# Quantised gated feed-forward, cross-attention and mixture-of-experts transformer block

A Trainium2 kernel in raw Bass, and a series of changes to it. Each change is traced through the code, then its result is given.

The kernel normalises 512 tokens in four tiles, runs a quantised gated feed-forward layer over 33 weight chunks, then cross-attention and an expert layer. Each engine has its own printed program, and named semaphores such as `w_lo`, `k_rs` and `o_hi` order them. Most matrix operands are split into a high part, written by the scalar engine, and a low remainder, written by the vector or Pool engine. The 16 key units pass from `k_square` through `k_mean`, `k_pow` and `k_high` to `k_low`, interleaved with the feed-forward work. The feed-forward product goes from `out_int` through `out_high` and `out_low` to the tensor engine's `down` products.

## The inputs

The reference program's inputs, by name, type and shape:

~~~text
x: float32 [2, 256, 512]
ctx_4096: float32 [2, 512, 512]
mask_1x1xSxS2_ff0: float32 [1, 1, 256, 512]
L0_xattn_x1_scale: float32 [1]
L0_xattn_x1_zp: float32 [1]
L0_xattn_x2_scale: float32 [1]
L0_xattn_x2_zp: float32 [1]
L0_ffn_w_gate: float32 [1376, 512]
L0_ffn_w_up: float32 [1376, 512]
L0_ffn_w_down: float32 [512, 1376]
L1_xattn_q_proj_w: float32 [4096, 512]
L1_xattn_k_proj_w: float32 [1024, 512]
L1_xattn_v_proj_w: float32 [1024, 512]
L1_xattn_o_proj_w: float32 [512, 4096]
L1_xattn_q_norm_w: float32 [128]
L1_xattn_k_norm_w: float32 [128]
L1_ffn_router_w: float32 [512, 16]
L1_ffn_router_b: float32 [16]
L1_ffn_router_bias: float32 [16]
L1_ffn_ew1: float32 [16, 512, 128]
L1_ffn_eb1: float32 [16, 128]
L1_ffn_ew2: float32 [16, 512, 128]
L1_ffn_eb2: float32 [16, 128]
L1_ffn_ew3: float32 [16, 128, 512]
L1_ffn_eb3: float32 [16, 512]
L1_ffn_sw1: float32 [512, 256]
L1_ffn_sb1: float32 [256]
L1_ffn_sw2: float32 [512, 256]
L1_ffn_sb2: float32 [256]
L1_ffn_sw3: float32 [256, 512]
L1_ffn_sb3: float32 [512]
~~~

## The kernel

This version passes the check below. Parts that the changes do not touch are left out, as marked.

~~~python
import concourse.bass as bass
from concourse import mybir
from contextlib import ExitStack
F32 = mybir.dt.float32
F16 = mybir.dt.float16
BF16 = mybir.dt.bfloat16
I32 = mybir.dt.int32
U16 = mybir.dt.uint16
ALU = mybir.AluOpType
ACT = mybir.ActivationFunctionType
AX = mybir.AxisListType
P = 128
B, SQ, D = 2, 256, 512
SKV = 512
TOK, KV = B * SQ, B * SKV
NT = TOK // P
KD = D // P
MT = KV // P
F = 1376
FT = (F + P - 1) // P
QB = 32
NCH = 3 * FT
H, HK, DH = 32, 8, 128
R = H // HK
NE, NS, INTER = 16, 2, 128
EX = NE + NS
EPS = 1e-5
MAGIC = 12582912.0
QMAX = 65535.0
TINY = 1e-12
SX = 16.0
SW = 64.0
SXW = SX * SW
SINT = 2.0 ** -8
SP = 1024.0
RAW = 4
LATE = 5
KB = 4
KW = 4
WS = FT
ER = 3
SC = 6
class Chain:
    def __init__(self, eng, sem):
        self.eng, self.sem, self.n, self.k = eng, sem, 0, 0
    def mark(self, ins):
        ins.then_inc(self.sem, 1)
        self.n, self.k = self.n + 1, self.k + 1
        return self.n
    def link(self, ins):
        self.eng.wait_ge(self.sem, self.mark(ins))
    def wait(self, value):
        self.eng.wait_ge(self.sem, value)
    def loop(self, lo, hi, per, body):
        base, k = self.n, self.k
        with self.eng.Fori(lo, hi) as i:
            self.n = base + (i - lo) * per
            body(i)
            assert self.k - k == per, (self.k - k, per)
        self.n = base + (hi - lo) * per
def expert_at(e):
    if not isinstance(e, int):
        return e + 1
    return 0 if e == 0 else 1 if e == EX - 1 else e + 1
def plain_loop(eng, lo, hi, body):
    with eng.Fori(lo, hi) as i:
        body(i)
def wait_apart(eng, sem, value, there):
    if not isinstance(value, int):
        eng.compute_val(value)
        eng.wait_ge(*there)
    eng.wait_ge(sem, value)
def block_kernel(nc, x, ctx, ctx_t, quant_par, ident_in, ffn_w, kv_w, mask, norm_w, wq, wo,
                 router_w, router_b, moe_w, moe_b, moe_b3, tri_in, out):
    es = ExitStack()
    with es:
        arena = es.enter_context(nc.sbuf_tensor("arena", [P, 204 * 256], F32))
        def carve(kib, shape, dtype=F32):
            n = 1
            for s in shape:
                n *= s
            words = n if dtype in (F32, I32) else n // 2
            start = int(kib * 256)
            v = arena[:, start:start + words]
# ... lines 85 to 150 left out
        def small(name, shape, dtype=F32):
            return es.enter_context(nc.sbuf_tensor(name, [P] + list(shape), dtype))
# ... lines 153 to 180 left out
        def one(v, i):
            return v[:, bass.ds(i, 1)].squeeze(1) if not isinstance(i, int) else v[:, i]
        def cols(v, a, n):
            return v[:, bass.ds(a, n)]
        ps = es.enter_context(nc.psum_tensor("ps", [P, 8, 512], F32))
        def bank(i):
            return one(ps, i)
        def hidden_bank(n, k):
            return bank(k + (KB if n == 0 else 0))
        def key_bank(u):
            return bank((0, 4, 5, 6)[u % KB])
        def quarters(v):
            return v.rearrange("p (a b) -> p a b", a=4)
        names = set()
        def sem(name):
            assert name not in names
            names.add(name)
            return es.enter_context(nc.semaphore(name))
# ... lines 199 to 218 left out
        f_ps, f_cp = sem("f_ps"), sem("f_cp")
        u_q, g_dq, s_y, gs_done = sem("u_q"), sem("g_dq"), sem("s_y"), sem("gs_done")
        p_int, p_done = sem("p_int"), sem("p_done")
        o_int, o_hi, o_lo, d_ps = sem("o_int"), sem("o_hi"), sem("o_lo"), sem("d_ps")
# ... lines 223 to 239 left out
        def _(sp):
# ... lines 241 to 245 left out
            def sp_wait(s, value):
                wait_apart(sp, s, value, (in_x, 16))
# ... lines 248 to 253 left out
            def kw_load(c):
                if c >= 1:
                    sp.wait_ge(kw_lo, KD * c)
                sp.dma_start(kw_raw, kv_w[(c + 2) % KW]).then_inc(in_kw, 16)
# ... lines 258 to 261 left out
            kw_load(2)
            plain_loop(sp, RAW, FT + 5, ring)
            kw_load(3)
            plain_loop(sp, FT + 5, NCH, ring)
            def turn_k(u):
                c, m = u // MT, u % MT
                sp.wait_ge(k_lo, u + 1)
                sp.dma_start_transpose(kt[:, 2 * R * c:2 * R * (c + 1), m * P:(m + 1) * P],
                                       ks[:, u % 2].rearrange("p a b -> p (a b)")).then_inc(k_tr[u % 2], 16)
# ... lines 271 to 284 left out
            def load_q(g):
                sp_wait(aw_lo, g * 8 - 4)
                src = wq[g] if isinstance(g, int) else wq[bass.ds(g, 1)].squeeze(0)
                sp.dma_start(aq_raw[:, 0], src).then_inc(in_aq, 16)
            def load_o(g):
                sp_wait(aw_lo, g * 8)
                src = wo[g] if isinstance(g, int) else wo[bass.ds(g, 1)].squeeze(0)
                sp.dma_start(ao_raw[:, 0], src).then_inc(in_ao, 16)
            def turn_p(j, s):
# ... lines 294 to 300 left out
            def load_experts(e):
                if e >= 1:
                    sp.wait_ge(in_me, 16 * e)
                sp.dma_start(me_raw[:, e], moe_w[expert_at(e)]).then_inc(in_me, 16)
# ... lines 305 to 327 left out
            load_o(3)
            plain_loop(sp, 2, HK - 2, four_turns)
            four_turns(HK - 2, False)
            for st in range(1, 4):
                turn_p(HK - 1, st)
            def expert_weights(e):
                sp_wait(in_me, e * 16)
                sp_wait(m_lo_out, e - ER + 1)
                w = expert_at(e)
                src = moe_w[w] if isinstance(w, int) else moe_w[bass.ds(w, 1)].squeeze(0)
                sp.dma_start(one(me_raw, e % ER), src).then_inc(in_me, 16)
            plain_loop(sp, ER, EX - 1, expert_weights)
            expert_weights(EX - 1)
            for t in range(NT):
# ... lines 342 to 345 left out
        def _(g):
# ... lines 347 to 350 left out
            def rstd(k, lo=0, hi=NT):
                g.wait_ge(var_ready, k + 1)
                g.tensor_tensor(rs[:, lo:hi], ve[:, lo:hi], nh[:, lo:hi], ALU.pow).then_inc(rstd_ready, 1)
            rstd(0)
            def ct_low(k):
                g.wait_ge(ct_hi, k + 1)
                g.tensor_tensor(ct[1][:, k], ctx_t_raw[:, k], ct[0][:, k], ALU.subtract).then_inc(ct_lo, 1)
            def kw_scale(c, k):
                if k == 0:
                    g.wait_ge(in_kw, 16 * (c + 1))
                g.tensor_scalar(kw_raw[:, k], kw_raw[:, k], SW, 1.0, ALU.mult, ALU.mult).then_inc(kw_sc, 1)
            def kw_low(c, k):
                g.wait_ge(kw_hi, KD * c + k + 1)
                g.tensor_tensor(kw[1][:, c % 2, k * D:(k + 1) * D], kw_raw[:, k], kw[0][:, c % 2, k * D:(k + 1) * D],
                                ALU.subtract).then_inc(kw_lo, 1)
            def kw_split(c):
                for k in range(KD):
                    kw_scale(c, k)
                for k in range(KD):
                    kw_low(c, k)
            def divide(n):
                g.wait_ge(w_inv, n + 1)
                v = one(raw, n % RAW).rearrange("p (a b) -> p a b", b=QB)
                s = one(dsi, n % SC).unsqueeze(2).broadcast_to([P, D // QB, QB])
                g.tensor_tensor(v, v, s, ALU.mult).then_inc(w_div, 1)
            def scale_back(n):
# ... lines 377 to 381 left out
                g.tensor_tensor(deq[n % 2].rearrange("p (a b) -> p a b", b=QB), v, s, ALU.mult).then_inc(w_deq, 1)
            def weights(n):
                scale_back(n)
                if n + 2 < NCH:
                    divide(n + 2)
            def v_low(u):
                g.wait_ge(v_cp, u + 1)
                c, m = u // MT, u % MT
                g.tensor_tensor(cols(vv[1][:, m], c * D, D), vf[c][:, u % 2], cols(vv[0][:, m], c * D, D),
                                ALU.subtract).then_inc(v_lo, 1)
            def k_pow(u):
                g.wait_ge(k_ms, u + 1)
                if u >= 2:
                    g.wait_ge(k_nm, u - 1)
                g.tensor_tensor(rk[:, u % 2], ss[:, u % 2], nh[:, 0:R], ALU.pow).then_inc(k_rs, 1)
            def k_low(u):
                g.wait_ge(k_hi, u + 1)
                g.tensor_tensor(ks[:, u % 2, :, DH:2 * DH], quarters(kn0[:, 0]), ks[:, u % 2, :, 0:DH],
                                ALU.subtract).then_inc(k_lo, 1)
# ... lines 401 to 428 left out
            divide(3)
            weights(2)
            for k in range(KD):
                kw_scale(2, k)
                if k < KD - 1:
                    weights(3 + k)
            for j in range(1, 5):
                weights(2 * j + 4)
                kw_low(2, j - 1)
                weights(2 * j + 5)
                v_low(MT + j)
            for j in range(3):
                weights(2 * j + 14)
                weights(2 * j + 15)
                v_low(MT + 5 + j)
            for k in range(KD):
                if k < 3:
                    weights(20 + k)
                kw_scale(3, k)
            assert 20 + 3 == 2 * FT + 1
            weights(2 * FT + 1)
            weights(2 * FT + 2)
            for k in range(KD):
                kw_low(3, k)
            for i in range(2, FT - 1):
                weights(2 * FT + 1 + i)
                u = i // 2 - 2
                if i % 2 == 0 and u >= 0:
                    k_pow(u)
                    if u >= 1:
# ... lines 459 to 477 left out
            def hidden_rstd(t):
                g.wait_ge(h_var, t + 1)
                g.tensor_tensor(rs[:, t:t + 1], ve[:, t:t + 1], nh[:, t:t + 1], ALU.pow).then_inc(h_rs, 1)
# ... lines 481 to 486 left out
            def q_pow(u):
                g.wait_ge(a_ms, u + 1)
                g.tensor_tensor(rk[:, 0], ss[:, 0], nh[:, 0:R], ALU.pow).then_inc(a_rs, 1)
            def attention_step(j, s, split=True):
                u = 4 * j + s
                if split:
                    attention_split(j + 1, (s - 1) // 2, (s - 1) % 2, lambda: q_pow(u + 1))
                elif u + 1 < HK * NT:
                    q_pow(u + 1)
# ... lines 496 to 508 left out
            def low_in(e, q):
                g.wait_ge(m_hi_in, e + 1)
                g.tensor_tensor(me[1][:, q, 0:2 * D], one(me_raw, e % ER)[:, 0:2 * D], me[0][:, q, 0:2 * D],
                                ALU.subtract).then_inc(m_lo_in, 1)
            def low_out(e, q):
                g.wait_ge(m_hi_out, e + 1)
                g.tensor_tensor(me[1][:, q, 2 * D:3 * D], one(me_raw, e % ER)[:, 2 * D:3 * D],
                                me[0][:, q, 2 * D:3 * D], ALU.subtract).then_inc(m_lo_out, 1)
# ... lines 517 to 523 left out
            def expert_turn(j):
                for s in range(2):
                    low_in(2 * j + s, s)
                    low_out(2 * j + s - 1, 1 - s)
            plain_loop(g, 1, EX // 2, expert_turn)
            low_out(EX - 1, 1)
        @block.scalar
        def _(a):
            def copy(out_, in_, scale=1.0, bias=0.0):
                return a.activation(out_, in_, ACT.Copy, scale=scale, bias=bias)
# ... lines 534 to 557 left out
            def hidden_high(n, scale):
                for k in range(KD):
                    a.wait_ge(xt_ps, KD * n + k + 1)
                    copy(xt[0][:, k], hidden_bank(n, k), scale).then_inc(xt_hi, 1)
# ... lines 562 to 567 left out
            def v_out(u):
                c, m = u // MT, u % MT
                src = bank(2 + u % 2 if u < MT else 4)
                a.wait_ge(v_ps, u + 1)
                copy(cols(vv[0][:, m], c * D, D), src, 1.0 / SW)
# ... lines 573 to 575 left out
            def k_square(u):
                a.wait_ge(k_ps, u + 1)
                if u >= 2:
                    a.wait_ge(k_ms, u - 1)
                a.activation(sq0[:, u % 2], key_bank(u), ACT.Square).then_inc(k_sq, 1)
            def k_high(u):
                a.wait_ge(k_rs, u + 1)
                if u >= 1:
                    a.wait_ge(k_lo, u)
                else:
                    a.wait_ge(kw_lo, KD * KW)
                for h in range(R):
                    ins = copy(kn0[:, 0, h * DH:(h + 1) * DH], key_bank(u)[:, h * DH:(h + 1) * DH],
                               rk[:, u % 2, h:h + 1])
                ins.then_inc(k_nm, 1)
                a.wait_ge(k_nm, u + 1)
                if u >= 2:
                    a.wait_ge(k_tr[u % 2], 16 * (u // 2))
                copy(ks[:, u % 2, :, 0:DH], quarters(kn0[:, 0])).then_inc(k_hi, 1)
# ... lines 595 to 601 left out
            round_weights(2)
            for u in range(3, MT - 1):
                v_out(u)
            hidden_high(0, 1.0)
            v_out(MT - 1)
            v_out(MT)
            def weight_high(n):
                a.wait_ge(w_t, n + 1)
                if n >= WS:
                    a.wait_ge(f_ps, n - WS + 1)
                copy(wf[0][:, n % WS], bank(2 + n % 2), SW).then_inc(w_hi, 1)
            def tile_out(n, dst):
                a.wait_ge(f_ps, n + 1)
                copy(dst[:, n % FT], bank(n % 2), aqp[:, 0, 4:5]).then_inc(f_cp, 1)
            def tile_turn(n, dst):
                weight_high(n + 1)
                round_weights(n + 3)
                tile_out(n, dst)
            weight_high(0)
            for n in range(FT):
                tile_turn(n, up)
                if n >= 4 and n % 2 == 0:
                    v_out(MT + n // 2 - 1)
                if 3 <= n < 3 + KD:
                    kw_high(2, [n - 3])
            for n in range(FT, 2 * FT):
                tile_turn(n, gate)
                if n in (FT + 1, FT + 3, FT + 5):
                    v_out(MT + 5 + (n - FT) // 2)
                if n >= 2 * FT - KD:
                    kw_high(3, [n - 2 * FT + KD])
            def gate_sigmoid(i):
                a.wait_ge(g_dq, i + 1)
                a.activation(sig[:, i % 2], gateq[:, i], ACT.Sigmoid, scale=aqp[:, 2, 3:4]).then_inc(own_a, 1)
                a.wait_ge(own_a, i + 1)
                copy(s16[:, i % 2], sig[:, i % 2], 65536.0).then_inc(s_y, 1)
            a.wait_ge(par_ready, 3)
            a.wait_ge(v_lo, 2 * MT)
            for i in range(FT):
                if i >= 2:
                    a.wait_ge(gs_done, i - 1)
                gate_sigmoid(i)
                if i < FT - 1:
                    weight_high(2 * FT + i + 1)
                if i < FT - 3:
                    round_weights(2 * FT + i + 3)
                u = i // 2
                if i % 2 and u < 5:
                    k_square(u)
                elif i % 2 == 0 and u >= 2:
                    k_high(u - 2)
            k_square(5)
            for u in range(4, 2 * MT):
                if u + 2 < 2 * MT:
                    k_square(u + 2)
                if u < 2 * MT - 1:
                    k_high(u)
            def attention_high(g_, part, k):
                n = g_ * 8 + part * 4 + k
                a.wait_ge(aw_sc, n + 1)
                copy(cols(one((aq, ao)[part][0], g_ % 2), k * D, D),
                     (aq_raw, ao_raw)[part][:, 0, k * D:(k + 1) * D]).then_inc(aw_hi, 1)
            def out_high(i):
                a.wait_ge(o_int, i + 1)
                copy(one(og[0], i), one(gateq, i), SINT).then_inc(o_hi, 1)
            out_high(0)
            out_high(1)
            k_high(2 * MT - 1)
            plain_loop(a, 2, FT, out_high)
            for k in range(4):
                attention_high(0, 0, k)
            for i in range(2):
                a.wait_ge(k_tr[i], 16 * MT)
            def tile_high(t):
                a.wait_ge(h_ps, t + 1)
                copy(xt[0][:, :, t * P:(t + 1) * P], quarters(bank(6 + t % 2)), SX).then_inc(h_hi, 1)
            def q_square(u):
                a.wait_ge(a_q, u + 1)
                a.activation(sqa[:, 0], bank(4), ACT.Square).then_inc(a_sq, 1)
            def q_high(u):
                a.wait_ge(a_qt, u + 1)
                copy(qt[0], quarters(bank(5)), nws[:, 0:1]).then_inc(a_qh, 1)
            def o_high(u):
                a.wait_ge(a_o, u + 1)
                copy(ot[0], quarters(bank(6)), 1.0 / SP).then_inc(a_oh, 1)
            def p_high(u, h):
                a.wait_ge(a_p, 4 * u + h + 1)
                if not isinstance(u, int) or u >= 1:
                    a.wait_ge(a_tr[h], 16 * u)
                copy(ph[:, h, 0], sc[:, h]).then_inc(a_ph, 1)
            def attention_step(j, s, split=True):
                u = 4 * j + s
                more = not isinstance(j, int) or u + 1 < HK * NT
                if more:
                    q_square(u + 1)
                if split:
                    for i in range(2):
                        attention_high(j + 1, (s - 1) // 2, 2 * ((s - 1) % 2) + i)
                for h in range(R):
                    a.wait_ge(a_sm, 4 * u + h + 1)
                    a.activation(sc[:, h], sc[:, h], ACT.Exp, bias=mneg[:, h:h + 1], scale=-1.0,
                                 accum_out=den[:, h:h + 1]).then_inc(a_e, 1)
                if isinstance(j, int) and u == 0:
                    tile_high(NT - 1)
                if more:
                    q_high(u + 1)
                for h in range(R):
                    p_high(u, h)
                if not isinstance(j, int) or u >= 1:
                    o_high(u - 1)
            tile_high(0)
            attention_high(0, 1, 0)
            attention_high(0, 1, 1)
            tile_high(1)
            q_square(0)
            tile_high(2)
            q_high(0)
            attention_high(0, 1, 2)
            attention_high(0, 1, 3)
            attention_step(0, 0, False)
            for s in range(1, 5):
                attention_step(0, s)
            with a.Fori(1, HK - 1) as j:
                for s in range(1, 5):
                    attention_step(j, s)
            def scale(e):
                wait_apart(a, in_me, (e + 1) * 16, (in_ctt, 16))
                copy(one(me_raw, e % ER), one(me_raw, e % ER), SW).then_inc(m_sc, 1)
            def high_in(e, q):
                if not isinstance(e, int) or e >= 2:
                    wait_apart(a, m_h, (e - 1) * 2, (in_ctt, 16))
                wait_apart(a, m_sc, e + 1, (in_ctt, 16))
                copy(me[0][:, q, 0:2 * D], one(me_raw, e % ER)[:, 0:2 * D]).then_inc(m_hi_in, 1)
            def high_out(e, q):
                if not isinstance(e, int) or e >= 2:
                    wait_apart(a, m_y, (e - 1) * NT, (in_ctt, 16))
                wait_apart(a, m_sc, e + 1, (in_ctt, 16))
                copy(me[0][:, q, 2 * D:3 * D], one(me_raw, e % ER)[:, 2 * D:3 * D]).then_inc(m_hi_out, 1)
# ... lines 740 to 761 left out
            def gates_out():
                a.wait_ge(g_t, 1)
                copy(gt[0:NE + 1, 0], bank(1)[0:NE + 1, :]).then_inc(g_c, 1)
# ... lines 765 to 790 left out
        def _(pe):
            def product(out_, lhs, rhs, first, last):
                pe.matmul(out_, lhs[0], rhs[0], start=first, stop=False)
                pe.matmul(out_, lhs[0], rhs[1], start=False, stop=False)
                return pe.matmul(out_, lhs[1], rhs[0], start=False, stop=last)
# ... lines 796 to 836 left out
            def v_unit(u):
# ... lines 838 to 841 left out
                elif u >= 2:
                    pe.wait_ge(v_cp, u - 1)
                kv_product(c, m, bank(2 + u % 2 if u < MT else 4)).then_inc(v_ps, 1)
            def k_unit(u):
                c, m = u // MT, u % MT
# ... lines 847 to 861 left out
            def weight_transposes(n):
# ... lines 863 to 868 left out
                mm.then_inc(w_t, 1)
            def tile(base, i, odd):
                n = base + i
                pe.wait_ge(w_lo, n + 1)
                if not isinstance(n, int) or n >= 2:
# ... lines 874 to 877 left out
                mm.then_inc(f_ps, 1)
            def step(base, i, odd):
                weight_transposes(base + i + 1)
                tile(base, i, odd)
            pe.wait_ge(xt_lo, KD)
            pe.wait_ge(v_cp, MT)
# ... lines 884 to 909 left out
            def down(i, t, first=False, last=False):
                lhs = [cols(one(h, i), t * P, P) for h in og]
                return product(bank(t), lhs, [one(h, i) for h in wf], first, last)
            def down_chunk(i, first=False):
                pe.wait_ge(o_lo, i + 1)
                for t in range(NT):
                    down(i, t, first)
            def down_tile(t):
                for i in range(FT - LATE, FT):
                    pe.wait_ge(o_lo, i + 1)
                    mm = down(i, t, last=i == FT - 1)
                mm.then_inc(d_ps, 1)
            def tile_transposes(t):
# ... lines 923 to 927 left out
                mm.then_inc(h_ps, 1)
            pe.wait_ge(w_lo, NCH)
            pe.wait_ge(k_nm, 2 * MT - 3)
            down_chunk(0, first=True)
            plain_loop(pe, 1, FT - LATE, down_chunk)
            pe.wait_ge(k_nm, 2 * MT)
            down_tile(0)
# ... lines 935 to 938 left out
            def q_unit(j, s):
# ... lines 940 to 944 left out
                t = s % 4
                if isinstance(j, int) and u < NT:
                    pe.wait_ge(h_lo, u + 1)
                for k in range(KD):
# ... lines 949 to 958 left out
            def scores(j, s):
                u, grp, b = 4 * j + s, j + s // 4, s % 4 // 2
                pe.wait_ge(a_ql, u + 1)
                if isinstance(j, int) and u == 0:
                    for i in range(2):
                        pe.wait_ge(k_tr[i], 16 * MT)
                for h in range(R):
                    if not isinstance(j, int) or u >= 1:
                        pe.wait_ge(a_sm, 4 * u - 3 + h)
                    else:
                        pe.wait_ge(h_out, h + 1)
                    rhs = [cols(one(kt, 2 * (grp) + i), b * SKV, SKV) for i in range(2)]
                    product(bank(h), [w[:, h] for w in qt], rhs, True, True).then_inc(a_s, 1)
            def values(j, s):
# ... lines 973 to 975 left out
                if not isinstance(j, int) or u >= 1:
                    pe.wait_ge(a_ol, u)
                else:
                    pe.wait_ge(h_lo, NT)
                for k in range(KD):
# ... lines 981 to 995 left out
            def attention_step(j, s):
# ... lines 997 to 1000 left out
                scores(j, s)
                if isinstance(j, int) and u == 0:
                    tile_transposes(NT - 1)
                if not isinstance(j, int) or u >= 2:
# ... lines 1005 to 1025 left out
            def hidden(e, q, pieces=((0, TOK),)):
# ... lines 1027 to 1029 left out
                for lo, hi in pieces:
                    for i in range(2):
                        if not isinstance(e, int) and i == 1:
                            pe.wait_ge(g_c, 1)
                        for k in range(KD):
# ... lines 1035 to 1038 left out
            def experts_out(e, q):
                biases = isinstance(e, int) and e == EX - 1
                if biases:
                    for t in range(NT):
# ... lines 1043 to 1066 left out
            for t in range(NT):
                for k in range(KD):
                    for i in range(2):
                        for w in range(2):
                            mm = pe.matmul(bank(7)[:, t * NE:(t + 1) * NE], xt[i][:, k, t * P:(t + 1) * P], rw[w][:, k],
                                           start=k + i + w == 0, stop=k == KD - 1 and i + w == 2)
            mm.then_inc(r_ps, 1)
            hidden(0, 0, ((TOK - P, TOK),))
# ... lines 1075 to 1090 left out
        def _(v):
            own = Chain(v, own_v)
            def tt(out_, x_, y_, op):
                return v.tensor_tensor(out_, x_, y_, op)
            def ts(out_, x_, s1, o1, s2=None, o2=ALU.bypass):
                return v.tensor_scalar(out_, x_, s1, s2, o1, o2)
            def stt(out_, x_, s_, y_, o1, o2):
                return v.scalar_tensor_tensor(out_, x_, s_, y_, o1, o2)
            def flat(w):
                return w.rearrange("p a b -> p (a b)")
# ... lines 1101 to 1113 left out
            def norm_var(lo=0, hi=NT):
                ts(ve[:, lo:hi], mv[:, lo:hi, 1], EPS, ALU.add).then_inc(var_ready, 1)
            def block_maxima(n):
                v.wait_ge(in_raw, 16 * (n + 1))
                src = one(raw, n % RAW).rearrange("p (a b) -> p a b", b=QB)
                return own.mark(v.tensor_reduce(one(dsc, n % SC), src, AX.X, ALU.max, apply_absolute_value=True))
            def scales(n, maxima):
                own.wait(maxima)
                s = one(dsc, n % SC)
                return own.mark(ts(s, s, 1.0 / 7.0, ALU.mult, TINY, ALU.max))
            def inverse_scales(n, scaled):
                own.wait(scaled)
                v.reciprocal(one(dsi, n % SC), one(dsc, n % SC)).then_inc(w_inv, 1)
            def block_scales(n):
                inverse_scales(n, scales(n, block_maxima(n)))
            def weight_low(n):
                v.wait_ge(w_hi, n + 1)
                stt(one(wf[1], n % WS), bank(2 + n % 2), SW, one(wf[0], n % WS), ALU.mult, ALU.subtract).then_inc(w_lo, 1)
# ... lines 1132 to 1169 left out
            for n in range(3):
                block_scales(n)
            def normalise(k):
                v.wait_ge(rstd_ready, k + 1)
                for t in range(NT):
                    i = ts(xn[:, t], xres[:, t], mv[:, t, 0:1], ALU.subtract, rs[:, t:t + 1], ALU.mult)
                    if k != 1 and t == NT - 1:
                        i.then_inc(xn_ready, 1)
                    else:
                        own.mark(i)
            normalise(1)
            own.wait(own.n)
            def extrema(src, col):
                own.mark(v.tensor_reduce(mm2[:, 0, bass.ds(col, 1)], src, AX.X, ALU.max))
                own.mark(v.tensor_reduce(mm2[:, 1, bass.ds(col, 1)], src, AX.X, ALU.min, negate=True))
            for t in range(NT):
                extrema(xn[:, t], t)
            own.wait(own.n)
            def parameters(k, n, factor):
                v.tensor_reduce(ext[:, :], mm2[:, :, 0:n], AX.X, ALU.max).then_inc(ext_ready, 1)
                v.wait_ge(ext_t, k + 1)
                own.link(v.tensor_reduce(row2[0:2, 0:1], bank(7)[0:2, 0:P], AX.X, ALU.max))
                ts(row2[0:2, 2:4], ident[0:2, 0:2], row2[0:2, 0:1], ALU.mult).then_inc(row_ready, 1)
                v.wait_ge(ext_b, k + 1)
                yinv, lo, hi, s, s4, inv, z = (aqp[:, k, i:i + 1] for i in range(7))
                own.link(ts(ext[:, :], bank(7)[:, P:P + 2], 0.0, ALU.max, factor, ALU.mult))
                own.link(tt(s, ext[:, 0:1], ext[:, 1:2], ALU.add))
                own.link(ts(s, s, 1.0 / QMAX, ALU.mult, TINY, ALU.max))
                own.link(v.reciprocal(inv, s))
                own.mark(ts(s4, s, 4.0, ALU.mult))
                own.mark(ts(yinv, inv, factor, ALU.mult))
                own.link(ts(z, ext[:, 1:2], inv, ALU.mult, MAGIC, ALU.add))
                own.link(ts(z, z, MAGIC + QMAX, ALU.min, MAGIC, ALU.subtract))
                if k == 0:
                    own.link(ts(lo, z, -1.0, ALU.mult, MAGIC, ALU.add))
                    ts(hi, lo, QMAX, ALU.add).then_inc(par_ready, 1)
                else:
                    ts(hi, z, -1.0, ALU.mult, QMAX, ALU.add).then_inc(par_ready, 1)
                v.wait_ge(par_ready, k + 1)
            def clip(dst, k):
                return ts(dst, dst, aqp[:, k, 1:2], ALU.max, aqp[:, k, 2:3], ALU.min)
            parameters(0, NT, 1.0)
            own.link(ts(flat(xn), flat(xn), aqp[:, 0, 0:1], ALU.mult, MAGIC, ALU.add))
            own.link(clip(flat(xn), 0))
            ts(flat(xn), flat(xn), MAGIC, ALU.subtract, SINT, ALU.mult).then_inc(xn_ready, 1)
            def hidden_low(n, scale):
                for k in range(KD):
                    v.wait_ge(xt_hi, KD * n + k + 1)
                    stt(xt[1][:, k], hidden_bank(n, k), scale, xt[0][:, k], ALU.mult, ALU.subtract).then_inc(xt_lo, 1)
            hidden_low(0, 1.0)
            def k_mean(u):
                v.wait_ge(k_sq, u + 1)
                if u >= 2:
                    v.wait_ge(k_rs, u - 1)
                ms = one(ss, u % 2)
                own.link(v.tensor_reduce(ms, quarters(one(sq0, u % 2)), AX.X, ALU.add))
                ts(ms, ms, 1.0 / (DH * SX * SX), ALU.mult, EPS * SW * SW, ALU.add).then_inc(k_ms, 1)
            def weights(n, between=None):
                m = block_maxima(n + 3)
                weight_low(n)
                m = scales(n + 3, m)
                if between:
                    between()
                inverse_scales(n + 3, m)
            def integer(dst, src, k):
                return ts(dst, src, aqp[:, k, 0:1], ALU.mult, aqp[:, k, 2:3], ALU.min)
            def with_tiles(base, after, per):
                def turn(i):
                    weights(base + i, lambda: after(i - 2))
                weights(base + 1)
                own.loop(2, FT, 2 + per, turn)
                weights(base + FT)
                after(FT - 2)
                after(FT - 1)
                own.wait(own.n)
            def up_after(i):
                v.wait_ge(f_cp, i + 1)
                extrema(one(up, i), i)
            def gate_after(i):
                v.wait_ge(f_cp, FT + i + 1)
                extrema(one(gate, i), i)
                integer(one(upq, i), one(up, i), 1).then_inc(u_q, 1)
            weights(0)
            with_tiles(0, up_after, 2)
            parameters(1, FT, 1.0)
            with_tiles(FT, gate_after, 2)
            parameters(2, FT, 1.0)
            own.link(ts(aqp[:, 2, 7:8], aqp[:, 2, 3:4], 2.0 ** -16, ALU.mult))
            def gate_front(i):
                integer(gateq[:, i], gate[:, i], 2).then_inc(g_dq, 1)
            def gated(i):
                v.wait_ge(s_y, i + 1)
                v.tensor_tensor_reduce(gate[:, i], s16[:, i % 2], gateq[:, i], 1.0, -3.0e38, ALU.mult, ALU.max,
                                       mm2[:, 0, i:i + 1]).then_inc(gs_done, 1)
            def least(i, done):
                v.wait_ge(done, i + 1)
                own.mark(v.tensor_reduce(mm2[:, 1, i:i + 1], gate[:, i], AX.X, ALU.min, negate=True))
            for i in range(2):
                gate_front(i)
            weights(2 * FT + 1)
            for i in range(2, FT):
                gate_front(i)
                gated(i - 2)
                if i + 3 >= FT:
                    weight_low(2 * FT + i)
                    least(i - 2, gs_done)
                else:
                    weights(2 * FT + i, lambda: least(i - 2, gs_done))
                if i % 2 and i >= 3:
                    k_mean(i // 2 - 1)
            for i in (FT - 2, FT - 1):
                gated(i)
                least(i, gs_done)
            own.wait(own.n)
            parameters(3, FT, aqp[:, 2, 7:8])
            own.link(tt(aqp[:, 3, 7:8], aqp[:, 3, 3:4], aqp[:, 1, 3:4], ALU.mult))
            def product_int(i):
                integer(gateq[:, i], gate[:, i], 3).then_inc(p_int, 1)
            def times_up(i):
                v.wait_ge(p_int, i + 1)
                v.wait_ge(u_q, i + 1)
                v.tensor_tensor_reduce(gate[:, i], gateq[:, i], upq[:, i], 1.0, -3.0e38, ALU.mult, ALU.max,
                                       mm2[:, 0, i:i + 1]).then_inc(p_done, 1)
            product_int(0)
            for i in range(FT):
                times_up(i)
                k_mean(4 + i)
                if i + 1 < FT:
                    product_int(i + 1)
                least(i, p_done)
            own.wait(own.n)
            parameters(4, FT, aqp[:, 3, 7:8])
            def out_int(i):
                integer(gateq[:, i], gate[:, i], 4).then_inc(o_int, 1)
            def out_low(i):
                v.wait_ge(o_hi, i + 1)
                stt(og[1][:, i], gateq[:, i], SINT, og[0][:, i], ALU.mult, ALU.subtract).then_inc(o_lo, 1)
            out_int(0)
            out_int(1)
            k_mean(2 * MT - 1)
            for i in range(FT):
                out_low(i)
                if i + 2 < FT:
                    out_int(i + 2)
            def tile_sum(t):
                v.wait_ge(d_ps, t + 1)
                stt(xres[:, t], bank(t), aqp[:, 4, 4:5], xres[:, t], ALU.mult, ALU.add).then_inc(h_out, 1)
                v.wait_ge(h_out, t + 1)
                own.link(v.bn_stats(st6[:, t], xres[:, t]))
                own.link(v.bn_aggr(mv[:, t], st6[:, t]))
                ts(ve[:, t:t + 1], mv[:, t, 1:2], EPS, ALU.add).then_inc(h_var, 1)
            def tile_norm(t):
                v.wait_ge(h_rs, t + 1)
                ts(xn[:, t], xres[:, t], mv[:, t, 0:1], ALU.subtract, rs[:, t:t + 1], ALU.mult).then_inc(h_nm, 1)
            def tile_low(t):
                v.wait_ge(h_hi, t + 1)
                piece = [w[:, :, t * P:(t + 1) * P] for w in xt]
                stt(piece[1], quarters(bank(6 + t % 2)), SX, piece[0], ALU.mult, ALU.subtract).then_inc(h_lo, 1)
            tile_sum(0)
            tile_norm(0)
            tile_sum(1)
            tile_low(0)
            tile_norm(1)
            tile_sum(2)
            tile_low(1)
            tile_norm(2)
            def q_mean(u):
                v.wait_ge(a_sq, u + 1)
                own.link(v.tensor_reduce(ss[:, 0], quarters(sqa[:, 0]), AX.X, ALU.add))
                ts(ss[:, 0], ss[:, 0], 1.0 / DH, ALU.mult, EPS * SXW * SXW, ALU.add).then_inc(a_ms, 1)
            def q_norm(u):
                v.wait_ge(a_rs, u + 1)
                if not isinstance(u, int) or u >= 1:
                    v.wait_ge(a_qt, u)
                tt(quarters(qn[:, 0]), quarters(bank(4)), rk[:, 0].unsqueeze(2).broadcast_to([P, R, DH]),
                   ALU.mult).then_inc(a_qn, 1)
            def q_low(u):
                v.wait_ge(a_qh, u + 1)
                stt(qt[1], quarters(bank(5)), nws[:, 0:1], qt[0], ALU.mult, ALU.subtract).then_inc(a_ql, 1)
            def o_low(u):
                v.wait_ge(a_oh, u + 1)
                stt(ot[1], quarters(bank(6)), 1.0 / SP, ot[0], ALU.mult, ALU.subtract).then_inc(a_ol, 1)
            def add_out(j, s):
                t = s % 4
                v.wait_ge(a_y, 4 * j + s + 1)
                stt(xres[:, t], bank(7), 1.0 / SXW, xres[:, t], ALU.mult, ALU.add).then_inc(a_x, 1)
            def score_min(j, s, h):
                u, t = 4 * j + s, s % 4
                if not isinstance(j, int) or u >= 1:
                    v.wait_ge(a_pl, 4 * u - 3 + h)
                wait_apart(v, a_s, 4 * u + h + 1, (in_mask, 16))
                v.tensor_tensor_reduce(sc[:, h], bank(h), mk[:, t % 2], -1.0 / SXW, 3.0e38, ALU.add, ALU.min,
                                       mneg[:, h:h + 1]).then_inc(a_sm, 1)
            def p_low(u, h):
                v.wait_ge(a_ph, 4 * u + h + 1)
                tt(ph[:, h, 1], sc[:, h], ph[:, h, 0], ALU.subtract).then_inc(a_pl, 1)
            def attention_step(j, s):
                u, t = 4 * j + s, s % 4
                more = not isinstance(j, int) or u + 1 < HK * NT
                if more:
                    q_mean(u + 1)
                for h in range(R):
                    if more and h == 2:
                        q_norm(u + 1)
                    score_min(j, s, h)
                for h in range(R):
                    v.wait_ge(a_e, 4 * u + h + 1)
                    if h == 0 and (not isinstance(j, int) or u >= 1):
                        v.wait_ge(a_p, 4 * u)
                    v.reciprocal(rden[:, h:h + 1], den[:, h:h + 1]).then_inc(a_rd, 1)
                if not isinstance(j, int) or u >= 2:
                    add_out(j, s - 2)
                if more:
                    q_low(u + 1)
                if isinstance(j, int) and u == 0:
                    tile_low(NT - 1)
                final = isinstance(j, int) and u == HK * NT - 1
                for h in range(R):
                    if final and h == 2:
                        o_low(u - 1)
                    p_low(u, h)
                if not final and (not isinstance(j, int) or u >= 1):
                    o_low(u - 1)
            q_mean(0)
# ... lines 1394 to 1402 left out
            def four_steps(j):
                for s in range(1, 5):
                    attention_step(j, s)
            own.loop(1, HK - 1, 4, four_steps)
            attention_step(HK - 1, 1)
            v.wait_ge(in_mp, 16 * 5)
# ... lines 1409 to 1416 left out
            def stats(lo, hi):
                v.wait_ge(a_x, HK * NT - NT + hi)
                for t in range(lo, hi):
                    own.mark(v.bn_stats(st6[:, t], xres[:, t]))
# ... lines 1421 to 1426 left out
            def expert_norm(k, lo, hi):
                v.wait_ge(rstd_ready, k + 1)
                for t in range(lo, hi):
                    ts(xn[:, t], xres[:, t], mv[:, t, 0:1], ALU.subtract, rs[:, t:t + 1], ALU.mult).then_inc(xe_ready, 1)
            def expert_low(t):
                v.wait_ge(xe_hi, t + 1)
                piece = [w[:, :, t * P:(t + 1) * P] for w in xt]
                stt(piece[1], quarters(bank(t)), SX, piece[0], ALU.mult, ALU.subtract).then_inc(xe_lo, 1)
# ... lines 1435 to 1467 left out
            def over(w, n):
                return w.unsqueeze(2).broadcast_to([P, NT, n])
# ... lines 1470 to 1494 left out
            def groups(w):
                return flat(w).rearrange("p (a b) -> p a b", b=4)
            def spread4(w):
                return flat(w).unsqueeze(2).broadcast_to([P, NT * 4, 4])
# ... lines 1499 to 1531 left out
def kernel(**inputs):
# ... lines 1533 to 1536 left out
    def rows(a, n):
        return a.reshape(n, P, -1).transpose(1, 0, 2)
    def every(a):
        return np.broadcast_to(a, (P,) + a.shape)
# ... lines 1541 to 1545 left out
    ident = np.eye(P, dtype=np.float32)
    ffn = np.zeros((NCH * P, D), np.float32)
    ffn[0:F] = get["L0_ffn_w_up"]
    ffn[FT * P:FT * P + F] = get["L0_ffn_w_gate"]
    down = np.zeros((D, FT * P), np.float32)
    down[:, 0:F] = get["L0_ffn_w_down"]
    ffn[2 * FT * P:] = down.reshape(KD, P, FT, P).transpose(2, 1, 0, 3).reshape(FT * P, D)
    ffn_w = ffn.reshape(NCH, P, D).transpose(1, 0, 2)
    kv = np.concatenate([get["L1_xattn_k_proj_w"], get["L1_xattn_v_proj_w"]]).T
    kv_w = kv.reshape(KD, P, 4, D).transpose(2, 1, 0, 3)
# ... lines 1556 to 1561 left out
    def first(shared, experts):
        return np.concatenate([shared.reshape(D, NS, INTER).transpose(1, 0, 2), experts])
# ... lines 1564 to 1576 left out
    for name, a in given.items():
        a = np.ascontiguousarray(a)
        arrays[f"in_{name}"] = a
        args[name] = nc.dram_tensor(f"in_{name}", a.shape, mybir.dt.from_np(a.dtype), kind="ExternalInput").ap()
    out = nc.dram_tensor("out_x", (P, NT, D), F32, kind="ExternalOutput").ap()
# ... lines 1582 to 1585 left out
~~~

## The check

Each version is built for the chip and then run in the instruction-level simulator with its race detector on. The run must end, and the outputs must be finite and agree with the reference within bounds. A version can fail by a data race (a PSUM bank conflict among them), a semaphore race, a deadlock, NaN or inf, wrong values, a read of memory that it has not written, or a refusal by the build. The simulator fills memory that was never written with NaN and refuses most reads of bytes that still belong to an earlier tile.

## Change 1, to the kernel above

~~~diff
--- before.py
+++ after.py
@@ -654,8 +654,7 @@
             for u in range(4, 2 * MT):
                 if u + 2 < 2 * MT:
                     k_square(u + 2)
-                if u < 2 * MT - 1:
-                    k_high(u)
+                k_high(u)
             def attention_high(g_, part, k):
                 n = g_ * 8 + part * 4 + k
                 a.wait_ge(aw_sc, n + 1)
@@ -664,10 +663,7 @@
             def out_high(i):
                 a.wait_ge(o_int, i + 1)
                 copy(one(og[0], i), one(gateq, i), SINT).then_inc(o_hi, 1)
-            out_high(0)
-            out_high(1)
-            k_high(2 * MT - 1)
-            plain_loop(a, 2, FT, out_high)
+            plain_loop(a, 0, FT, out_high)
             for k in range(4):
                 attention_high(0, 0, k)
             for i in range(2):
@@ -1305,12 +1301,12 @@
                 v.wait_ge(o_hi, i + 1)
                 stt(og[1][:, i], gateq[:, i], SINT, og[0][:, i], ALU.mult, ALU.subtract).then_inc(o_lo, 1)
             out_int(0)
-            out_int(1)
-            k_mean(2 * MT - 1)
             for i in range(FT):
+                if i + 1 < FT:
+                    out_int(i + 1)
                 out_low(i)
-                if i + 2 < FT:
-                    out_int(i + 2)
+                if i == 0:
+                    k_mean(2 * MT - 1)
             def tile_sum(t):
                 v.wait_ge(d_ps, t + 1)
                 stt(xres[:, t], bank(t), aqp[:, 4, 4:5], xres[:, t], ALU.mult, ALU.add).then_inc(h_out, 1)
~~~

The scalar engine issues the last `k_high` before a single `out_high` loop over all chunks, and the vector engine interleaves `out_int(i + 1)` with `out_low(i)`, placing `k_mean(2 * MT - 1)` after `out_low(0)`. Two things are to be checked: whether each `out_low(i)` finds its `gateq` integers already written, and whether the waits on `o_hi` and `k_rs` between the two queues form no cycle.

`out_int(0)` stands before the loop, and turn `i` issues `out_int(i + 1)` while `i + 1 < FT`, so indices 0 to 10 are each written once. `out_low(i)` waits for `o_hi` at `i + 1`, which `out_high(i)` raises after its own wait for `o_int` at `i + 1`. Each `out_low(i)` therefore finds its integers in `gateq`.

The scalar queue holds `k_high(15)` and behind it all of `out_high`. The vector queue holds `out_int(0)`, `out_int(1)`, `out_low(0)`, then `k_mean(15)`. The Trainium skill's page "PSUM — Partial Sum Buffer" calls both queues strict FIFO, so a parked entry holds what follows.

`k_high(15)` needs `k_rs` at 16, which only `k_pow(15)` supplies, and that needs `k_ms` at 16. `k_mean(0)` to `k_mean(14)` give 15. The sixteenth stands behind `out_low(0)`, which needs `o_hi` at 1. `o_hi` is 0, because `out_high(0)` stands behind `k_high(15)`. The circle is closed, and the tensor engine's `down_chunk(0)` waits for an `o_lo` that never comes.

Verdict: it deadlocks.

Result: the version deadlocked.

~~~text
DeadlockException: Deadlock detected!
simulate(): machine quiescent with 30 timeline(s) still parked — deadlock:
  core 0 I-163: parked on SemWait { wait: SyncWait { sync_type: semaphore, id: 152, ant_name: Some("k_lo"), wait_mode: sem_ge_imm, wait_value: Some(15), wait_reg: None }, receive_overhead_ns: 0 }
  core 0 I-1974: parked on SemWait { wait: SyncWait { sync_type: semaphore, id: 149, ant_name: Some("k_rs"), wait_mode: sem_ge_imm, wait_value: Some(16), wait_reg: None }, receive_overhead_ns: 4 }
  core 0 I-3776: parked on DeviceAcquire { device: Engine { engine: PE, component: WAIT_STAGE }, role: OTHER, parts: DeviceParts { mask: 65535, mode: 0 } }
[cut]
~~~

## Change 2, to the kernel above

~~~diff
--- before.py
+++ after.py
@@ -1305,12 +1305,12 @@
                 v.wait_ge(o_hi, i + 1)
                 stt(og[1][:, i], gateq[:, i], SINT, og[0][:, i], ALU.mult, ALU.subtract).then_inc(o_lo, 1)
             out_int(0)
-            out_int(1)
-            k_mean(2 * MT - 1)
             for i in range(FT):
+                if i + 1 < FT:
+                    out_int(i + 1)
                 out_low(i)
-                if i + 2 < FT:
-                    out_int(i + 2)
+                if i == 0:
+                    k_mean(2 * MT - 1)
             def tile_sum(t):
                 v.wait_ge(d_ps, t + 1)
                 stt(xres[:, t], bank(t), aqp[:, 4, 4:5], xres[:, t], ALU.mult, ALU.add).then_inc(h_out, 1)
~~~

On the vector engine, `out_int` now runs one chunk ahead of `out_low` within the loop, and `k_mean(2 * MT - 1)` moves from before the loop to after `out_low(0)`. Two things are to be checked: whether `o_hi` can reach 1 before the scalar engine needs `k_rs` at `2 * MT`, and whether every `out_int(i)` is still issued exactly once and before the `out_high(i)` that waits for it.

The scalar engine issues `out_high(0)`, `out_high(1)`, `k_high(2 * MT - 1)` and then the loop from 2. The vector engine issues `out_int(0)`, `out_int(1)`, `out_low(0)`, `k_mean(15)`. `out_high(0)` needs only `o_int` at 1, so it raises `o_hi` to 1 while `k_high(15)` is still behind it. `out_low(0)` passes. `k_mean(15)` then needs `k_sq` at 16, from `k_square(15)` issued at `u = 13`, and `k_rs` at 14. It raises `k_ms` to 16, `k_pow(15)` raises `k_rs` to 16, and `k_high(15)` proceeds.

`out_int` is issued for 0 before the loop and for 1 to 10 inside it, 11 calls in index order. `out_high(1)` needs `o_int` at 2, and `out_int(1)` precedes `out_low(0)`. For larger indices, `out_int(i + 1)` precedes `out_low(i)`, which waits for `o_hi` at `i + 1`. So `out_high(i + 1)` never depends on an `out_low` that comes after it. Each `out_low(i)` also follows `out_int(i)` through `o_int` and `o_hi`, so the integers it reads are complete.

Verdict: it passes the check.

Result: the version passed the check.

## Change 3, on top of change 2

~~~diff
--- before.py
+++ after.py
@@ -664,10 +664,7 @@
             def out_high(i):
                 a.wait_ge(o_int, i + 1)
                 copy(one(og[0], i), one(gateq, i), SINT).then_inc(o_hi, 1)
-            out_high(0)
-            out_high(1)
-            k_high(2 * MT - 1)
-            plain_loop(a, 2, FT, out_high)
+            plain_loop(a, 0, FT, out_high)
             for k in range(4):
                 attention_high(0, 0, k)
             for i in range(2):
~~~

On the scalar engine, the separate `out_high(0)`, `out_high(1)` and `k_high(2 * MT - 1)` calls are replaced by one `plain_loop` running `out_high` from 0 to `FT`. Two things are to be checked: whether `out_high` keeps pace with the order of `out_int` and `out_low`, and whether `k_high` is still issued for every `u` below `2 * MT`, so that `k_nm` and `k_hi` reach their awaited counts.

In the version it starts from, the vector engine issues `out_int(0)`, then `out_int(i + 1)` ahead of `out_low(i)`. The new loop runs `out_high(0)` to `out_high(10)`, each waiting for `o_int` at `i + 1` and raising `o_hi` for `out_low(i)`. Integer `i` is issued before `out_low(i)` blocks on it, so all 11 turns pass and the pace holds.

`k_high` is called for 0 to 3 in the gate loop, and for 4 to 14 in the loop that keeps `if u < 2 * MT - 1`. The removed line was the only call for 15. `k_nm` and `k_hi` therefore stop at 15.

The tensor engine stands at `pe.wait_ge(k_nm, 2 * MT)`, which needs 16, ahead of `down_tile(0)`. `d_ps` stays 0, so the vector engine parks in `tile_sum(0)`. `k_low(15)` needs `k_hi` at 16, so `k_lo` stops at 15 and `turn_k(15)` cannot start. The scalar engine can never pass `a.wait_ge(k_tr[i], 16 * MT)` for `i = 1`, and no later printed line raises `k_nm`. The engines wait forever.

Verdict: it deadlocks.

Result: the version deadlocked.

~~~text
DeadlockException: Deadlock detected!
simulate(): machine quiescent with 33 timeline(s) still parked — deadlock:
  core 0 I-166: parked on SemWait { wait: SyncWait { sync_type: semaphore, id: 152, ant_name: Some("k_lo"), wait_mode: sem_ge_imm, wait_value: Some(16), wait_reg: None }, receive_overhead_ns: 0 }
  core 0 I-1999: parked on SemWait { wait: SyncWait { sync_type: semaphore, id: 185, ant_name: Some("aw_sc"), wait_mode: sem_ge_imm, wait_value: Some(1), wait_reg: None }, receive_overhead_ns: 8 }
  core 0 I-2001: parked on DeviceAcquire { device: Engine { engine: Activation, component: WAIT_STAGE }, role: OTHER, parts: DeviceParts { mask: 65535, mode: 0 } }
  core 0 I-2003: parked on DeviceAcquire { device: Engine { engine: Activation, component: WAIT_STAGE }, role: OTHER, parts: DeviceParts { mask: 65535, mode: 0 } }
[cut]
~~~

## Change 4, to the kernel above

~~~diff
--- before.py
+++ after.py
@@ -1225,20 +1225,23 @@
                 own.link(v.tensor_reduce(ms, quarters(one(sq0, u % 2)), AX.X, ALU.add))
                 ts(ms, ms, 1.0 / (DH * SX * SX), ALU.mult, EPS * SW * SW, ALU.add).then_inc(k_ms, 1)
             def weights(n, between=None):
-                m = block_maxima(n + 3)
-                weight_low(n)
-                m = scales(n + 3, m)
+                if n + 5 < NCH:
+                    m = block_maxima(n + 5)
+                if n % 2 and n + 2 < NCH:
+                    weight_low(n + 2)
+                if n + 5 < NCH:
+                    m = scales(n + 5, m)
                 if between:
                     between()
-                inverse_scales(n + 3, m)
+                if n + 5 < NCH:
+                    inverse_scales(n + 5, m)
             def integer(dst, src, k):
                 return ts(dst, src, aqp[:, k, 0:1], ALU.mult, aqp[:, k, 2:3], ALU.min)
-            def with_tiles(base, after, per):
-                def turn(i):
+            def with_tiles(base, after):
+                weights(base)
+                weights(base + 1)
+                for i in range(2, FT):
                     weights(base + i, lambda: after(i - 2))
-                weights(base + 1)
-                own.loop(2, FT, 2 + per, turn)
-                weights(base + FT)
                 after(FT - 2)
                 after(FT - 1)
                 own.wait(own.n)
@@ -1249,10 +1252,12 @@
                 v.wait_ge(f_cp, FT + i + 1)
                 extrema(one(gate, i), i)
                 integer(one(upq, i), one(up, i), 1).then_inc(u_q, 1)
-            weights(0)
-            with_tiles(0, up_after, 2)
+            weight_low(1)
+            for n in range(3, 5):
+                block_scales(n)
+            with_tiles(0, up_after)
             parameters(1, FT, 1.0)
-            with_tiles(FT, gate_after, 2)
+            with_tiles(FT, gate_after)
             parameters(2, FT, 1.0)
             own.link(ts(aqp[:, 2, 7:8], aqp[:, 2, 3:4], 2.0 ** -16, ALU.mult))
             def gate_front(i):
@@ -1266,15 +1271,12 @@
                 own.mark(v.tensor_reduce(mm2[:, 1, i:i + 1], gate[:, i], AX.X, ALU.min, negate=True))
             for i in range(2):
                 gate_front(i)
-            weights(2 * FT + 1)
+            for i in range(2):
+                weights(2 * FT + i)
             for i in range(2, FT):
                 gate_front(i)
                 gated(i - 2)
-                if i + 3 >= FT:
-                    weight_low(2 * FT + i)
-                    least(i - 2, gs_done)
-                else:
-                    weights(2 * FT + i, lambda: least(i - 2, gs_done))
+                weights(2 * FT + i, lambda: least(i - 2, gs_done))
                 if i % 2 and i >= 3:
                     k_mean(i // 2 - 1)
             for i in (FT - 2, FT - 1):
~~~

The vector engine computes block scales five chunks ahead instead of three, calls `weight_low(n + 2)` only for odd `n`, and unrolls the `with_tiles` loops. Two things are to be checked: whether `block_maxima(n + 5)` can run that far ahead within the `RAW` slots of `raw` and `SC` slots of `dsc`, and whether every chunk's `wf[1]` is written and `w_lo` reaches each count the tensor engine awaits.

`block_maxima(n)` waits for `in_raw` at `16 * (n + 1)`, so the slot it reads has been loaded. `block_scales(3)` and `block_scales(4)` use `dsc` slots 3 and 4 of 6, apart from the slots of chunks 0 to 2. `own.wait` orders `scales` after the maxima and the reciprocal after the scales. Up to `with_tiles`, running ahead reads nothing unwritten.

`w_lo` is raised in `weight_low`, whose output is `one(wf[1], n % WS)`. The calls are now `weight_low(1)`, then `weight_low(n + 2)` for odd `n` from 1 to 29. That makes 16 calls, for chunks 1, 3, up to 31, and no even chunk gets a low half.

`weight_low(1)` comes first, waits for `w_hi` at 2, writes slot 1 and raises `w_lo` to 1. The tensor engine's `tile` for chunk 0 waits `pe.wait_ge(w_lo, n + 1)`, that is 1, and starts. The count stands for slot 0 of `wf[1]`, which nobody has filled, so the product reads unwritten bytes. A second fault, 16 `weight_low` calls against `pe.wait_ge(w_lo, NCH)` at 33, lies later in the tensor engine's program.

Verdict: it reads memory that it has not written, or goes out of bounds.

Result: the version read memory that it had not written, or went out of bounds.

~~~text
RuntimeError: Attempt to read data for sbuf tensor arena (id: 6) accessed memory that's uninitialized
~~~
